# A change to a kernel

A Trainium2 kernel in raw Bass for eight cores. Each change is traced through the code before it is run; then its result is given, and at the end why.

## The inputs

From the reference program:

~~~python
kernel_name = 'mk_xattn_ffn_d2_seqx_r8_0dd54a'
~~~

The reference program's inputs, by name, type and shape, before any split over the cores:

~~~text
x: float32 [8, 256, 256]
ctx_2048: float32 [8, 64, 256]
L0_xattn_ln_w: float32 [256]
L0_xattn_ln_b: float32 [256]
L0_xattn_wq: float32 [2048, 256]
L0_xattn_wq_scale: float32 []
L0_xattn_q_in_scale: float32 [256]
L0_xattn_wqx: float32 [2048, 256]
L0_xattn_wqx_scale: float32 []
L0_xattn_qx_in_scale: float32 [256]
L0_xattn_wk: float32 [1024, 256]
L0_xattn_wk_scale: float32 []
L0_xattn_k_in_scale: float32 [256]
L0_xattn_wv: float32 [1024, 256]
L0_xattn_wv_scale: float32 []
L0_xattn_v_in_scale: float32 [256]
L0_xattn_w_kv_x: float32 [2048, 256]
L0_xattn_qln_w: float32 [128]
L0_xattn_qln_b: float32 [128]
L0_xattn_kln_w: float32 [128]
L0_xattn_kln_b: float32 [128]
L0_xattn_qxln_w: float32 [128]
L0_xattn_qxln_b: float32 [128]
L0_xattn_kxln_w: float32 [128]
L0_xattn_kxln_b: float32 [128]
L0_xattn_wproj: float32 [256, 4096]
L0_xattn_proj_w_scale: float32 []
L0_xattn_proj_in_scale: float32 []
L0_xattn_proj_smooth: float32 [4096]
L0_ffn_expert_bias: float32 [8]
L0_ffn_gate_w: float32 [8, 256]
L0_ffn_w1: float32 [8, 128, 256]
L0_ffn_w2: float32 [8, 256, 128]
L0_ffn_w3: float32 [8, 128, 256]
L0_ffn_sw1: float32 [128, 256]
L0_ffn_sw2: float32 [256, 128]
L0_ffn_sw3: float32 [128, 256]
L1_xattn_wq: float32 [256, 256]
L1_xattn_bq: float32 [256]
L1_xattn_wkv: float32 [512, 256]
L1_xattn_bkv: float32 [512]
L1_xattn_wp: float32 [256, 256]
L1_xattn_bp: float32 [256]
L1_ffn_select_weight: float32 [8, 256, 8]
L1_ffn_select_mean_diff: float32 [8, 256]
L1_ffn_imp_center: float32 [8]
L1_ffn_imp_slope: float32 [8]
L1_ffn_lora_update: float32 [8, 256, 8]
L1_ffn_lora_degen: float32 [8, 256, 8]
L1_ffn_bias_w: float32 [8, 256]
L1_ffn_debias_w: float32 [8, 256]
~~~

## The kernel

This version passes the check below. Parts that the changes do not touch are left out, as marked.

~~~python
import concourse.bass as bass
from concourse import mybir
from contextlib import ExitStack
import numpy as np
F32 = mybir.dt.float32
F32R = mybir.dt.float32r
BF16 = mybir.dt.bfloat16
F16 = mybir.dt.float16
U16 = mybir.dt.uint16
U32 = mybir.dt.uint32
ALU = mybir.AluOpType
ACT = mybir.ActivationFunctionType
AX = mybir.AxisListType
CORES = 8
B, S, SC, D, HD = 1, 256, 64, 256, 128
G, NH = 8, 16
KT = D // 128
TT = S // 128
# ... lines 19 to 21 left out
HEAD_SCALE = 1.0 / float(np.sqrt(HD))
Q_IN, QX_IN, K_IN, V_IN = range(4)
PARAMS = KT * 6 + 6 + 8 + 2 * NH
FP8_SHIFT = 2.0 ** 8
FP8_TOP = FP8_MAX / FP8_SHIFT
# ... lines 27 to 30 left out
    def tick(self, instruction):
        self.count += 1
        return instruction.then_inc(self.semaphore, 1)
    def settle(self):
        self.engine.wait_ge(self.semaphore, self.count)
# ... lines 36 to 46 left out
def attention_layer0(nc, sem, sb, early_sb, ps, P, work, w_q, xs_parts, x, ctxT, x1, x1_ready, ident, minus_half,
# ... lines 48 to 51 left out
    KINDS = (K_IN, Q_IN, QX_IN, V_IN)
    K_BANKS, CK_BANK, V_BANK, CV_BANKS = ((2, 3), (6, 7)), 4, 5, (5, 4)
    CHUNK = 512
# ... lines 55 to 57 left out
    vin = params[:, 0:KT * 6].rearrange("p (t n) -> p t n", t=KT)
    sca, vec, smooth = (params[:, first:first + n] for first, n in ((KT * 6, 6), (KT * 6 + 6, 8), (KT * 6 + 14, 2 * NH)))
    inv_smooth = sb("inv_smooth", [128, 2 * NH])
    inv_in = sb("inv_in", [128, 4, KT])
    in_scale = sb("in_scale", [128, 4, KT])
    in_affine = sb("in_affine", [128, 4, KT, 2])
    out_scale = sb("out_scale", [128, 1])
    q_affine = sb("q_affine", [128, 2, 2])
# ... lines 66 to 69 left out
    xs_hi, xs_lo = xs_parts[:, 0], xs_parts[:, 1]
# ... lines 71 to 96 left out
    w_kv = early_sb("w_kv", [128, 2, 2, KT, CHUNK], F32R)
    w_kvx = early_sb("w_kvx", [128, 2, 2, KT, CHUNK])
    z = early_sb("z", [128, TT, D])
    y_in = early_sb("y_in", [128, 4, KT * S], BF16)
    clipped_in = early_sb("clipped_in", [128, 2, KT * S], F16)
    xq = early_sb("xq", [128, 2, KT, S], F16)
    k_stats = early_sb("k_stats", [128, 2, TT, HALF_G, 3])
    k_var = early_sb("k_var", [128, 2, TT, HALF_G])
    k_norm = early_sb("k_norm", [128, TT, NG])
    kx_stats = early_sb("kx_stats", [2 * SC, HALF_G, 3])
    kx_norm = early_sb("kx_norm", [2 * SC, CHUNK])
    ps_q, ps_s = ps[:, 0:2], ps[:, 2:4]
    ps_pxT = ps[:, 4, 0:128]
    ps_pT = ps[:, 5].rearrange("p (k s) -> p k s", k=TT)
    ps_o = [(ps[:, own, 0:S], ps[:, cross, at:at + S]) for own, cross, at in (*[(6, 6, S)] * PAIR, (0, 1, 0), (6, 1, 0))]
    ps_out = ps[:, 7].rearrange("p (t d) -> p t d", t=TT)
    ps_zT = [ps[:, b, 0:S] for b in (5, 4)]
    ps_kx = ps[0:2 * SC, CK_BANK]
    def semaphores(names):
        return [sem("a0_" + name) for name in names.split()]
    (params_in, ctx_in, w_kx_in, w_vx_in, w_k0_in, w_k1_in, w_v0_in, w_v1_in, w_out_in, x_in, consts_ready,
     scales_ready, exp_warmed, blocks_zeroed) = semaphores(
# ... lines 119 to 126 stand in the diff
                                      "kT0_ready kT1_ready v_done v0_ready v1_ready")
    (kx_done, kx_var_ready, kx_rstd_ready, kx_shift_ready, kx_norm_ready, kxT_done, kxT_ready,
     vx_ready) = semaphores("kx_done kx_var_ready kx_rstd_ready kx_shift_ready kx_norm_ready kxT_done kxT_ready "
                            "vx_ready")
    (q_raw_ready, q_var_ready, q_rstd_ready, q_shift_ready, q_norm0_ready, q_norm1_ready, qT_done) = semaphores(
        "q_raw_ready q_var_ready q_rstd_ready q_shift_ready q_norm0_ready q_norm1_ready qT_done")
    (scores_done, top_ready, exp_ready, p_ready, pT_done, pT_ready, pv_done, y_ready, cat_ready,
     out_done, pxT_ready, y_cross_ready) = semaphores(
         "scores_done top_ready exp_ready p_ready pT_done pT_ready pv_done y_ready cat_ready out_done pxT_ready "
         "y_cross_ready")
    dve_order, pool_order = semaphores("dve_order pool_order")
    def head(i):
        return 0 <= i < NH
    def scored(step):
        return {-2: 0, -1: -1}.get(step, step + 1)
    def group_at(step, ahead):
        g, odd = divmod(step + ahead, 2)
        return g if not odd and 0 <= g < G else None
    def raws_done(g):
        return TT * g
    def context_in(which, loaded):
        for half in range(2):
            nc.sync.dma_start(w_kvx[:, which, half].rearrange("p t n -> p (t n)"), P["w_kvx"][which, half]
                              ).then_inc(loaded, 16)
# ... lines 151 to 156 stand in the diff
        context_in(1, w_vx_in)
    def gpsimd(pool, beside):
        pool_ticks = Ticks(pool, pool_order)
        tick, settle = pool_ticks.tick, pool_ticks.settle
        def keys_or_values_in(which, half, loaded):
            nc.gpsimd.dma_start(w_kv[:, which, half].rearrange("p t n -> p (t n)"), P["w_kv"][which, half]
                                ).then_inc(loaded, 16)
        def queries_in(g):
            nc.gpsimd.dma_start(w_q[:, g].rearrange("p t n -> p (t n)"), P["w_q"][g]).then_inc(w_q_in[g], 16)
        def output_in():
            nc.gpsimd.dma_start(w_out[:].rearrange("p c n -> p (c n)"), P["w_out"]).then_inc(w_out_in, 16)
        def power(var, out, var_ready, value, ready):
            pool.wait_ge(var_ready, value)
            rows, columns = out.shape
            nc.gpsimd.tensor_tensor(out, var, minus_half[0:rows, 0:columns], ALU.pow).then_inc(ready, 1)
        def keys_power(half):
            power(k_var[:, half].rearrange("p t g -> p (t g)"), k_rstd[:, half].rearrange("p t g -> p (t g)"),
                  k_var_ready, half + 1, k_rstd_ready)
        def queries_power(g):
            wait(pool, q_norm0_ready, g)
            power(q_var[:].rearrange("p t j -> p (t j)"), q_rstd[:].rearrange("p t j -> p (t j)"),
                  q_var_ready, g + 1, q_rstd_ready)
        def queries_normalised(g):
            pool.wait_ge(q_shift_ready, g + 1)
            wait(pool, qT_done, 2 * g)
            for j in range(4):
                cols = slice(j * HD, (j + 1) * HD)
                last = nc.gpsimd.tensor_scalar(q_norm[:, 0, cols], q_raw[:, g % 2, 0, cols], q_rstd[:, 0, j:j + 1],
                                               q_shift[:, j:j + 1], ALU.mult, ALU.add)
# ... lines 186 to 188 left out
        keys_or_values_in(0, 0, w_k0_in)
# ... lines 190 to 193 left out
        keys_or_values_in(0, 1, w_k1_in)
        nc.gpsimd.memset(vx[:], 0.0).then_inc(blocks_zeroed, 1)
        pool.wait_ge(consts_ready, 2)
        power(mv[:, :, 1], rstd[:], x_var_ready, 1, x_rstd_ready)
        keys_or_values_in(1, 0, w_v0_in)
        keys_or_values_in(1, 1, w_v1_in)
        for g in range(1, 4):
            queries_in(g)
        keys_power(0)
        queries_power(0)
        power(kx_var[:], kx_rstd[:], kx_var_ready, 1, kx_rstd_ready)
        queries_in(4)
        output_in()
        keys_power(1)
        for g in range(5, G):
            queries_in(g)
        for n in STEPS:
            if (g := group_at(n, 4)) is not None:
                queries_power(g)
            if (g := group_at(n, 4)) is not None:
                queries_normalised(g)
            beside(n)
    def scalar(act):
# ... lines 217 to 223 stand in the diff
        def input_high(i):
            act.wait_ge(xq_ready, i + 1)
            for kt in range(KT if i else 1):
                last = nc.scalar.activation(xs_hi[:, KINDS[i], kt, :], xq[:, i % 2, kt, :], ACT.Copy,
                                            scale=in_scale[:, KINDS[i], kt:kt + 1])
            last.then_inc(xs_hi_ready, 1)
        def context_normalised():
            act.wait_ge(kx_shift_ready, 1)
            act.wait_ge(kx_rstd_ready, 1)
            for j in range(HALF_G):
                cols = slice(j * HD, (j + 1) * HD)
                last = nc.scalar.activation(kx_norm[:, cols], ps_kx[:, cols], ACT.Identity, scale=kx_rstd[:, j:j + 1],
                                            bias=kx_shift[:, j:j + 1])
            last.then_inc(kx_norm_ready, 1)
        def context_values_out(c):
            act.wait_ge(vx_done, c + 1)
            act.wait_ge(blocks_zeroed, 1)
            for t in range(TT):
                keys = slice(t * SC, (t + 1) * SC)
                last = nc.scalar.activation(vx[keys, t, c * CHUNK:(c + 1) * CHUNK], ps[keys, CV_BANKS[c]], ACT.Copy)
            last.then_inc(vx_ready, 1)
        def keys_normalised(half):
            act.wait_ge(k_shift_ready, half + 1)
            for j in range(HALF_G):
                at = half * CHUNK + j * HD
                last = nc.scalar.activation(k_norm[:, 0, at:at + HD], ps[:, K_BANKS[half][0], j * HD:(j + 1) * HD],
                                            ACT.Identity, scale=k_rstd[:, half, 0, j:j + 1],
                                            bias=k_shift[:, half, j:j + 1])
            last.then_inc(k_norm0_ready, 1)
        def keys_out(half):
            act.wait_ge(kT_done, 2 * half + 1)
            first = half * HALF_G
            nc.scalar.activation(kT[:, first:first + 2].rearrange("p g s -> p (g s)"), ps[:, K_BANKS[half][0]],
                                 ACT.Identity, scale=vec[:, 2:3], bias=vec[:, 3:4]).then_inc(kT0_ready, 1)
        def values_out(half):
            act.wait_ge(v_done, 2 * half + 1)
            nc.scalar.activation(v[:, 0, half * CHUNK:(half + 1) * CHUNK], ps[:, V_BANK], ACT.Copy
                                 ).then_inc(v0_ready, 1)
        def first_queries_normalised():
            act.wait_ge(q_shift_ready, 1)
            for j in range(4):
                cols = slice(j * HD, (j + 1) * HD)
# ... lines 266 to 271 stand in the diff
                                 bias=q_affine[:, 0, 1:2]).then_inc(qT_ready, 1)
        def queries_raw(g):
            for t in range(TT):
                act.wait_ge(q_done, TT * g + t + 1)
                wait(act, (q_norm0_ready, q_norm1_ready)[t], g - 1)
                nc.scalar.activation(q_raw[:, g % 2, t, :], ps_q[:, t, :], ACT.Copy).then_inc(q_raw_ready, 1)
        def queries_out(g):
            for kind in range(2):
                act.wait_ge(qT_done, 2 * g + kind + 1)
                wait(act, scores_done, TT * (2 * g - 2))
                nc.scalar.activation(qT[:, g % 2, kind, :], ps_q[:, kind, :], ACT.Identity,
                                     scale=q_affine[:, kind, 0:1], bias=q_affine[:, kind, 1:2]).then_inc(qT_ready, 1)
        def exponential(i, t):
            s = i % 2
            act.wait_ge(top_ready, TT * i + t + 1)
            nc.scalar.activation(p[:, s, t], ps_s[:, t, 0:S], ACT.Exp, bias=top[:, s, t, 0:1],
                                 accum_out=total[:, s, t, 0:1])
            nc.scalar.activation(px[:, s, t], ps_s[:, t, S:S + SC], ACT.Exp, bias=top[:, s, t, 1:2],
                                 accum_out=total[:, s, t, 1:2]).then_inc(exp_ready, 1)
        def exponentials(i):
            wait(act, pT_done, i - 1)
# ... lines 293 to 297 left out
            nc.scalar.activation(pT[:, i % 2], ps_pT, ACT.Copy)
            nc.scalar.activation(pxT[:, i % 2], ps_pxT, ACT.Copy).then_inc(pT_ready, 1)
        def pair_probabilities_out(i):
            act.wait_ge(pT_done, i + 1)
            wait(act, pv_done, i - 1)
            nc.scalar.activation(pT[:, i % 2], ps_pT, ACT.Copy).then_inc(pT_ready, 1)
        def over_smooth(i):
            act.wait_ge(pv_done, i + 1)
            wait(act, cat_ready, i - 1)
            for part in range(2):
                c = part * NH + i
                last = nc.scalar.activation(y[:, i % 2, part * S:(part + 1) * S], ps_o[i][part], ACT.Copy,
                                            scale=inv_smooth[:, c:c + 1])
            last.then_inc(y_ready, 1)
        def pair_over_smooth(i):
            act.wait_ge(pv_done, i + 1)
            wait(act, cat_ready, i - 1)
            for j in range(TT):
                rows = slice(j * 128, (j + 1) * 128)
                last = nc.scalar.activation(y[:, i % 2, rows], ps_o[i][0][:, rows], ACT.Copy,
                                            scale=inv_smooth[:, PAIR + j:PAIR + j + 1])
# ... lines 319 to 329 stand in the diff
        input_high(2)
        input_scaled(3)
        input_high(3)
        keys_normalised(0)
        first_queries_normalised()
        values_out(0)
        context_normalised()
        keys_out(0)
        first_queries_out()
        for n in STEPS:
            if n == -2:
                exponentials(0)
                values_out(1)
                keys_normalised(1)
                queries_raw(1)
                keys_out(1)
                context_values_out(0)
            if n == -1:
                queries_raw(2)
                context_values_out(1)
            if (g := group_at(n, 5)) is not None and n >= 0:
# ... lines 351 to 355 left out
            if head(n - 1):
                over_smooth(n - 1)
            if head(n):
                probabilities_out(n)
        exponential(PAIR + 1, 0)
        pair_probabilities_out(PAIR)
        exponential(PAIR + 1, 1)
        over_smooth(PAIR - 1)
        pair_over_smooth(PAIR)
        pair_probabilities_out(PAIR + 1)
        pair_over_smooth(PAIR + 1)
    def vector(dve, beside):
        ticks = Ticks(dve, dve_order)
        tick, settle = ticks.tick, ticks.settle
        def input_parameters():
            for kind in range(4):
                tick(nc.vector.tensor_scalar(inv_in[:, kind, :], vin[:, :, 2 + kind], FP8_SHIFT, None, ALU.mult))
            settle()
            tick(nc.vector.reciprocal(inv_in[:], inv_in[:]))
            settle()
# ... lines 376 to 395 stand in the diff
            settle()
            for t in range(TT):
                tick(nc.vector.bn_aggr(mv[:, t, :], stats[:, t, :]))
            settle()
            nc.vector.tensor_scalar(mv[:, :, 1], mv[:, :, 1], 1.0 + EPS, EPS * EPS, ALU.mult, ALU.add
                                    ).then_inc(x_var_ready, 1)
        def normalised():
            dve.wait_ge(x_rstd_ready, 1)
            for t in range(TT):
                last = nc.vector.tensor_scalar(z[:, t, :], x[:, t, :], mv[:, t, 0:1], rstd[:, t:t + 1],
                                               ALU.subtract, ALU.mult)
            last.then_inc(z_ready, 1)
        def fp8_rounded(values, clipped, out):
            tick(nc.vector.tensor_scalar(clipped, values, FP8_TOP, -FP8_TOP, ALU.min, ALU.max))
            settle()
# ... lines 411 to 427 stand in the diff
            fp8_rounded(y_in[:, i], clipped_in[:, i % 2], xq[:, i % 2].rearrange("p k s -> p (k s)")
                        ).then_inc(xq_ready, 1)
# ... lines 430 to 436 stand in the diff
                    in1=xs_hi[:, KINDS[i], kt, :].bitcast(F32), op0=ALU.mult, op1=ALU.subtract)
            last.then_inc(xs_ready, 1)
        def pair_statistics(stats, src):
            tick(nc.vector.bn_stats(stats.rearrange("p a n -> p (a n)"), src.rearrange("p (a f) -> p f a", a=2)))
        def variances(var, stats, ready):
            settle()
            nc.vector.tensor_scalar(var, stats, 1.0 / HD, EPS, ALU.mult, ALU.add).then_inc(ready, 1)
        def key_statistics(half, t):
            dve.wait_ge(k_done, 2 * half + t + 1)
            for j in range(0, HALF_G, 2):
                pair_statistics(k_stats[:, half, t, j:j + 2], ps[:, K_BANKS[half][t], j * HD:(j + 2) * HD])
        def key_variances(half):
            variances(k_var[:, half].rearrange("p t g -> p (t g)"),
                      k_stats[:, half].rearrange("p t g n -> p (t g) n")[:, :, 2], k_var_ready)
        def key_shifts(half):
            dve.wait_ge(k_rstd_ready, half + 1)
            nc.vector.scalar_tensor_tensor(out=k_shift[:, half], in0=k_stats[:, half, 0, :, 1], scalar=-1.0,
                                           in1=k_rstd[:, half, 0], op0=ALU.mult, op1=ALU.mult
                                           ).then_inc(k_shift_ready, 1)
        def keys_normalised(half):
            for j in range(HALF_G):
                at = half * CHUNK + j * HD
                last = nc.vector.tensor_scalar(k_norm[:, 1, at:at + HD], ps[:, K_BANKS[half][1], j * HD:(j + 1) * HD],
# ... lines 460 to 462 left out
        def keys_out(half):
            dve.wait_ge(kT_done, 2 * half + 2)
            first = half * HALF_G + 2
            nc.vector.tensor_scalar(kT[:, first:first + 2].rearrange("p g s -> p (g s)"), ps[:, K_BANKS[half][1]],
                                    vec[:, 2:3], vec[:, 3:4], ALU.mult, ALU.add).then_inc(kT1_ready, 1)
# ... lines 468 to 471 left out
            dve.wait_ge(kx_done, 1)
            for j in range(0, HALF_G, 2):
                pair_statistics(kx_stats[:, j:j + 2], ps_kx[:, j * HD:(j + 2) * HD])
            variances(kx_var[:], kx_stats[:, :, 2], kx_var_ready)
        def context_shifts():
            dve.wait_ge(kx_rstd_ready, 1)
            nc.vector.scalar_tensor_tensor(out=kx_shift[:], in0=kx_stats[:, :, 1], scalar=-1.0, in1=kx_rstd[:],
                                           op0=ALU.mult, op1=ALU.mult).then_inc(kx_shift_ready, 1)
        def context_keys_out():
            dve.wait_ge(kxT_done, 1)
            nc.vector.tensor_scalar(kxT[:].rearrange("p g a s -> p (g a s)"), ps[:, CK_BANK], vec[:, 6:7], vec[:, 7:8],
                                    ALU.mult, ALU.add).then_inc(kxT_ready, 1)
        def first_query_statistics(t):
            dve.wait_ge(q_done, t + 1)
            for j in range(0, 4, 2):
                pair_statistics(q_stats[:, t, j:j + 2], ps_q[:, t, j * HD:(j + 2) * HD])
        def first_queries_normalised():
            for j in range(4):
                cols = slice(j * HD, (j + 1) * HD)
                last = nc.vector.tensor_scalar(q_norm[:, 1, cols], ps_q[:, 1, cols], q_stats[:, 1, j, 1:2],
# ... lines 492 to 497 stand in the diff
        def query_statistics(g):
            for t in range(TT):
                dve.wait_ge(q_raw_ready, raws_done(g - 1) + t + 1)
                wait(dve, q_norm1_ready, g)
                for j in range(0, 4, 2):
                    pair_statistics(q_stats[:, t, j:j + 2], q_raw[:, g % 2, t, j * HD:(j + 2) * HD])
        def query_variances():
            variances(q_var[:], q_stats[:, :, :, 2], q_var_ready)
        def query_shifts(g):
            dve.wait_ge(q_rstd_ready, g + 1)
            wait(dve, q_norm0_ready, g)
            nc.vector.scalar_tensor_tensor(out=q_shift[:], in0=q_stats[:, 0, :, 1], scalar=-1.0, in1=q_rstd[:, 0, :],
                                           op0=ALU.mult, op1=ALU.mult).then_inc(q_shift_ready, 1)
        def queries_normalised(g):
            wait(dve, qT_done, 2 * g)
            for j in range(4):
                cols = slice(j * HD, (j + 1) * HD)
                last = nc.vector.tensor_scalar(q_norm[:, 1, cols], q_raw[:, g % 2, 1, cols], q_stats[:, 1, j, 1:2],
                                               q_rstd[:, 1, j:j + 1], ALU.subtract, ALU.mult)
            last.then_inc(q_norm1_ready, 1)
# ... lines 518 to 538 left out
        def pair_cross_over_smooth(i):
            dve.wait_ge(pv_done, i + 1)
            dve.wait_ge(cat_ready, i - 1)
            for j in range(TT):
                rows, c = slice(j * 128, (j + 1) * 128), NH + PAIR + j
                last = nc.vector.tensor_scalar(y[:, i % 2, S + j * 128:S + (j + 1) * 128], ps_o[i][1][:, rows],
                                               inv_smooth[:, c:c + 1], None, ALU.mult)
            last.then_inc(y_cross_ready, 1)
        def output_rounded(i):
            s = i % 2
            dve.wait_ge(y_ready, i + 1)
            wait(dve, y_cross_ready, i - PAIR + 1)
            wait(dve, out_done, i - CAT_SLOTS + 1)
            fp8_rounded(y[:, s], clipped[:, s], cat[:, i % CAT_SLOTS].rearrange("p i s -> p (i s)")
                        ).then_inc(cat_ready, 1)
        def result(t):
            dve.wait_ge(out_done, PAIR + t + 1)
            nc.vector.scalar_tensor_tensor(out=x1[:, t], in0=ps_out[:, t], scalar=out_scale[:, 0:1], in1=x[:, t],
                                           op0=ALU.mult, op1=ALU.add).then_inc(x1_ready, 1)
        dve.wait_ge(x_in, 16)
        statistics(x)
# ... lines 560 to 566 stand in the diff
        input_rounded(1)
        input_low(0)
        input_rounded(2)
        input_low(1)
        key_statistics(0, 0)
        input_low(2)
# ... lines 573 to 578 stand in the diff
        first_query_statistics(1)
        query_variances()
        keys_normalised(0)
        context_statistics()
        query_shifts(0)
        first_queries_normalised()
        context_shifts()
        keys_out(0)
        first_queries_out()
        values_out(0)
        context_keys_out()
        for t in range(TT):
            key_statistics(1, t)
        key_variances(1)
        for n in STEPS:
            if head(scored(n)):
                tops(scored(n))
            if (g := group_at(n, 4)) is not None and g != 1:
                query_variances()
            if n == -2:
# ... lines 599 to 614 left out
            if (g := group_at(n, 4)) is not None and g != 1:
                query_shifts(g)
                queries_normalised(g)
            beside(n)
        tops(PAIR + 1)
        pair_cross_out(PAIR)
        output_rounded(PAIR - 2)
        probability(PAIR + 1, 0)
        beside(PAIR)
        probability(PAIR + 1, 1)
        pair_cross_over_smooth(PAIR)
        output_rounded(PAIR - 1)
        output_rounded(PAIR)
        pair_cross_out(PAIR + 1)
        def second_pair_scaled():
            pair_cross_over_smooth(PAIR + 1)
        def second_pair_rounded():
            output_rounded(PAIR + 1)
        return result, second_pair_scaled, second_pair_rounded
    def tensor(pe, beside):
# ... lines 635 to 640 stand in the diff
                    last = nc.tensor.transpose(ps_zT[kt][:, t * 128:(t + 1) * 128], z[:, t, kt * 128:(kt + 1) * 128],
                                               ident[:])
            last.then_inc(zT_done, 1)
        def linear(out, kind, t, w, done):
            rows = slice(t * 128, (t + 1) * 128)
            for kt in range(KT):
                for n, part in enumerate((xs_hi, xs_lo)):
                    last = nc.tensor.matmul(out, part[:, kind, kt, rows], w[:, kt], start=kt + n == 0,
                                            stop=kt + n == KT)
            if done:
                last.then_inc(done, 1)
        def context_keys():
            pe.wait_ge(ctx_in, 16)
            pe.wait_ge(w_kx_in, 32)
            pe.wait_ge(y_in_ready, len(KINDS))
            for kt in range(KT):
                for c in range(2):
                    last = nc.tensor.matmul(ps[c * SC:(c + 1) * SC, CK_BANK], ctxT[:, kt, 0],
                                            w_kvx[:, 0, c, kt], start=kt == 0, stop=kt == KT - 1,
                                            skip_group_check=True)
            last.then_inc(kx_done, 1)
        def context_keys_transposed():
            pe.wait_ge(kx_norm_ready, 1)
            for j in range(HALF_G):
                last = nc.tensor.transpose(ps[:, CK_BANK, j * 2 * SC:(j + 1) * 2 * SC],
                                           kx_norm[:, j * HD:(j + 1) * HD], ident[:])
            last.then_inc(kxT_done, 1)
        def context_values(c):
            pe.wait_ge((v1_ready, kxT_ready)[c], (2, 1)[c])
            pe.wait_ge(w_vx_in, 32)
            for kt in range(KT):
# ... lines 672 to 682 stand in the diff
            for i in range(2):
                for gg in range(2):
                    for t in range(TT):
                        g = half * HALF_G + 2 * i + gg
                        last = nc.tensor.transpose(ps[:, K_BANKS[half][i], gg * S + t * 128:gg * S + (t + 1) * 128],
                                                   k_norm[:, t, g * HD:(g + 1) * HD], ident[:])
                last.then_inc(kT_done, 1)
        def values(t, half):
            pe.wait_ge((w_v0_in, w_v1_in)[half], 16)
            pe.wait_ge(xs_ready, KINDS.index(V_IN) + 1)
            if t:
                pe.wait_ge(v0_ready, half + 1)
            elif half:
                pe.wait_ge(v1_ready, half)
            linear(ps[:, V_BANK], V_IN, t, w_kv[:, 1, half], v_done)
        def queries(g):
            pe.wait_ge(w_q_in[g], 16)
            wait(pe, q_raw_ready, raws_done(g - 1))
            wait(pe, qT_ready, 2 if g == 1 else 2 * g - 2)
            places = [(n, t) for t in range(TT) for n in range(2)]
            for n, t in places if g else sorted(places):
                kind, cols = (Q_IN, QX_IN)[n], slice(n * 2 * HD, (n + 1) * 2 * HD)
                pe.wait_ge(xs_ready, KINDS.index(kind) + 1)
                linear(ps_q[:, t, cols], kind, t, w_q[:, g, :, cols], q_done if n else None)
        def queries_transposed(g):
# ... lines 708 to 711 left out
            for kind in range(2):
                for h in range(2):
                    for t in range(TT):
                        col = (2 * kind + h) * HD
                        last = nc.tensor.transpose(ps_q[:, kind, h * S + t * 128:h * S + (t + 1) * 128],
# ... lines 717 to 759 left out
                                        stop=True)
            last.then_inc(pv_done, 1)
        def projected(i):
            pe.wait_ge(cat_ready, i + 1)
            if i == 0:
                pe.wait_ge(w_out_in, 16)
            for part in range(2):
                for t in range(TT):
                    last = nc.tensor.matmul(ps_out[:, t, :], cat[:, i % CAT_SLOTS, part, t * 128:(t + 1) * 128],
                                            w_out[:, part * NH + i, :], start=i + part + t == 0, stop=False,
                                            skip_group_check=True)
            last.then_inc(out_done, 1)
        def pair_projected(i):
            t = i - PAIR
            pe.wait_ge(cat_ready, i + 1)
            wait(pe, x1_ready, t)
            for part in range(2):
                for j in range(TT):
                    last = nc.tensor.matmul(ps_out[:, t, :], cat[:, i % CAT_SLOTS, part, j * 128:(j + 1) * 128],
                                            w_out[:, part * NH + PAIR + j, :], start=False,
                                            stop=part + j == TT, skip_group_check=True)
# ... lines 781 to 789 stand in the diff
        queries_transposed(0)
        values(1, 0)
        context_keys_transposed()
        for n in STEPS:
            if n == -2:
                scores(0)
                values(0, 1)
                queries(1)
                values(1, 1)
                keys_transposed(1)
                context_values(0)
                queries(2)
                context_values(1)
            if n >= 0 and head(scored(n)):
                scores(scored(n))
            if head(n - 1):
                values_weighted(n - 1)
            if head(n):
                probabilities_transposed(n)
            if head(n - PROJECTED_LATER):
                projected(n - PROJECTED_LATER)
# ... lines 811 to 830 left out
def row_tile_layers(nc, sem, sb, ps, P, work, w_q, xs_parts, ctx2T, x1, x1_ready, ident, minus_half, freed, freed_at,
# ... lines 832 to 841 left out
    HALF = D // OT * SC // DH
# ... lines 843 to 885 left out
    half = sb("half", [128, TT, NE])
# ... lines 887 to 896 left out
    w_kv = sb("w_kv", [128, KT, 2 * D])
# ... lines 898 to 945 left out
    def semaphores(prefix, names):
        return [sem(prefix + name) for name in names.split()]
    (moe_in, a1_in, f1_in, consts_ready, padding_made, masks_made, w_whole_ready, diag_ready, own_ready, kk_done, kk_ready, vv_done,
     wT_done, wT_ready, scales_done, wp_scale_ready, bq_over_ready, k_blocks_ready, v_blocks_ready,
     late_order) = semaphores(
        "late_", "moe_in a1_in f1_in consts_ready padding_made masks_made w_whole_ready diag_ready own_ready kk_done kk_ready vv_done "
        "wT_done wT_ready scales_done wp_scale_ready bq_over_ready k_blocks_ready v_blocks_ready order")
    (m_var_ready, m_rstd_ready, z_ready, zT_done, zT_ready, logits_done, m_exp_ready, chosen_ready, up_high_in,
     up_low_ready, zT_high_ready, zT_low_ready, up_done, th_ready,
     h_ready, hT_done, hT_ready, down_done, x2_ready) = semaphores(
        "m_", "var_ready rstd_ready z_ready zT_done zT_ready logits_done exp_ready chosen_ready up_high_in "
        "up_low_ready zT_high_ready zT_low_ready up_done th_ready "
        "h_ready hT_done hT_ready down_done x2_ready")
    (a_var_ready, a_rstd_ready, inv_ready, inv_diag_ready, whole_ready, wholeT_done, xT_ready, q_done, qT_ready, scores_done, shifted_ready,
     a_exp_ready, pT_done, pT_ready, pT_beside_ready, o_done, o_whole_ready, oT_done, oqT_ready, out_done, biased_ready,
     x3_ready) = semaphores(
        "a1_", "var_ready rstd_ready inv_ready inv_diag_ready whole_ready wholeT_done xT_ready q_done qT_ready scores_done shifted_ready "
        "exp_ready pT_done pT_ready pT_beside_ready o_done o_whole_ready oT_done oqT_ready out_done biased_ready x3_ready")
    (f_var_ready, f_rstd_ready, rows_ready, rowsT_done, rowsT_ready, zz_ready, dots_done, norm_ready, sq_ready,
     arg_ready, f_exp_ready, f_chosen_ready, cT_done, cT_ready, back_done, twice_ready, result_ready) = semaphores(
# ... lines 966 to 981 left out
    def sync(sp):
        def by_rows(name):
            return P[name].rearrange("(t p) n -> p t n", p=128)
        sp.wait_ge(freed, freed_at)
        for dst, src in ((gate_w[:], by_rows("gate_w")), (gate_b[:], P["gate_b"].partition_broadcast(128))):
            sp.dma_start(dst, src).then_inc(moe_in, 16)
        for dst, src in ((w_raw[:, 0], by_rows("a1_wq")), (w_raw[:, 1], by_rows("a1_wp")), (w_kv[:], by_rows("a1_wkv")),
# ... lines 989 to 991 left out
            sp.dma_start(dst, src).then_inc(a1_in, 16)
        for dst, src in ((w_f[:], by_rows("f1_w")), (debias[:], by_rows("f1_debias")),
                         (center[:], P["f1_center"].partition_broadcast(128)),
                         (slope[:], P["f1_slope"].partition_broadcast(128))):
            sp.dma_start(dst, src).then_inc(f1_in, 16)
        for dst, src in ((up[:].rearrange("p e t n -> p (e t n)"), P["up"]),
                         (down[:].rearrange("p e n -> p (e n)"), P["down"])):
            sp.dma_start(dst, src).then_inc(moe_in, 16)
        sp.wait_ge(padding_made, 1)
        sp.dma_start(back[0:BACK], P["f1_back"]).then_inc(f1_in, 16)
        for t in range(TT):
            sp.wait_ge(result_ready, t + 1)
            sp.dma_start(out.rearrange("(p t) d -> p t d", p=128)[:, t], scaled[:, t]).then_inc(out_stored, 16)
        sp.wait_ge(out_stored, 16 * TT)
    def gpsimd(pool):
# ... lines 1007 to 1041 left out
        def biased(t):
            pool.wait_ge(x2_ready, t + 1)
            pool.wait_ge(a1_in, A1_IN)
            nc.gpsimd.tensor_tensor(x2_biased[:, t], x2[:, t], bp_rows[:], ALU.add).then_inc(biased_ready, 1)
        def twice_kept(t):
            pool.wait_ge(rows_ready, TT)
            nc.gpsimd.tensor_tensor(twice[:, t], x3[:, t], rows[:, t], ALU.add).then_inc(twice_ready, 1)
# ... lines 1049 to 1071 left out
    def scalar(act):
# ... lines 1073 to 1086 left out
        def rows_out(t):
            act.wait_ge(zT_done, t + 1)
# ... lines 1089 to 1119 left out
        def exponentials(t, ot):
            act.wait_ge(shifted_ready, OT * t + ot + 1)
            part = p[:, t, ot * HALF:(ot + 1) * HALF]
            nc.scalar.activation(part, part, ACT.Exp, scale=x_soft[:, t:t + 1]).then_inc(a_exp_ready, 1)
# ... lines 1124 to 1188 left out
    def vector(dve):
        ticks = Ticks(dve, late_order)
        tick, settle = ticks.tick, ticks.settle
        def weights_whole(w):
# ... lines 1193 to 1200 left out
            for i in range(OT):
                last = nc.vector.tensor_scalar(w_raw[:, w, i], w_raw[:, w, i], w_inv[:, w, i:i + 1], NEAREST, ALU.mult,
                                               ALU.add)
# ... lines 1204 to 1224 left out
        def value_blocks():
            dve.wait_ge(vv_done, 1)
            tick(nc.vector.tensor_tensor(values[:], ps[:, VV_BANK, 0:D], bv_rows[:], ALU.add))
# ... lines 1228 to 1244 left out
        def variance_ready(layer, t, ready):
            settle()
            nc.vector.tensor_scalar(mv[:, layer, t, 1:2], mv[:, layer, t, 1:2], EPS, None, ALU.add).then_inc(ready, 1)
# ... lines 1248 to 1262 left out
        def router_scores(t):
            dve.wait_ge(m_exp_ready, t + 1)
            tick(nc.vector.tensor_scalar(score[:, t], score[:, t], 1.0, None, ALU.add))
# ... lines 1266 to 1268 left out
            tick(nc.vector.tensor_tensor(choice[:, t], score[:, t], gate_b[:], ALU.add))
# ... lines 1270 to 1276 left out
        def expert_weights(t):
# ... lines 1278 to 1280 left out
            tick(nc.vector.scalar_tensor_tensor(out=chosen[:, t], in0=number[:], scalar=best_no[:, t, 1:2],
                                                in1=chosen[:, t], op0=ALU.is_equal, op1=ALU.add))
# ... lines 1283 to 1288 left out
        def hidden(u):
            t, e, s = unit(u)
            dve.wait_ge(th_ready, u + 1)
            tick(nc.vector.scalar_tensor_tensor(out=gated[:, s], in0=th[:, s], scalar=1.0, in1=ps[:, up_bank(u), 0:HID],
                                                op0=ALU.add, op1=ALU.mult))
# ... lines 1294 to 1298 left out
        def experts_added(t):
            dve.wait_ge(down_done, NE * (t + 1))
            nc.vector.tensor_tensor(x2[:, t], ps[:, SUM_BANKS[t], 0:D], x1[:, t], ALU.add).then_inc(x2_ready, 1)
# ... lines 1302 to 1307 left out
        def rows_whole(t):
# ... lines 1309 to 1318 left out
            nc.vector.tensor_scalar(centered[:, t], centered[:, t], x_step[:, t:t + 1], NEAREST, ALU.mult, ALU.add
# ... lines 1320 to 1334 left out
        def output_whole(t):
# ... lines 1336 to 1349 left out
            nc.vector.tensor_scalar(o[:, t], o[:, t], o_inv[:, t:t + 1], NEAREST, ALU.mult, ALU.add
# ... lines 1351 to 1356 left out
        def attention_added(t):
            dve.wait_ge(biased_ready, t + 1)
            settle()
            nc.vector.tensor_tensor(x3[:, t], scaled[:, t], x2_biased[:, t], ALU.add).then_inc(x3_ready, 1)
# ... lines 1361 to 1374 left out
        def gate_arguments():
            dve.wait_ge(zz_ready, TT)
            dve.wait_ge(dots_done, TT)
            nc.vector.scalar_tensor_tensor(out=norm[:], in0=products[:, :, NS:NS + N], scalar=-2.0,
                                           in1=spread(zz[:], [128, TT, N]), op0=ALU.mult, op1=ALU.add
# ... lines 1380 to 1386 left out
            tick(nc.vector.tensor_reduce(f_score[:], sq[:].rearrange("p t (n s) -> p t n s", s=SEL), AX.X, ALU.add))
# ... lines 1388 to 1391 left out
        def adapter_chosen():
            dve.wait_ge(f_exp_ready, 1)
            tick(nc.vector.tensor_scalar(f_score[:], f_score[:], 1.0, None, ALU.add))
# ... lines 1395 to 1431 left out
        def beside(step):
            if step in UP_LOW_STEPS:
                i = UP_LOW_STEPS.index(step)
                up_lows(i, i + 1)
            if step in WHOLE_STEPS:
                weights_whole(WHOLE_STEPS.index(step))
# ... lines 1438 to 1441 left out
        def layers(first_layers_result, second_pair_scaled, second_pair_rounded):
# ... lines 1443 to 1445 left out
            normalised(0, 0, x1, z, m_rstd_ready, z_ready)
# ... lines 1447 to 1453 left out
            for u in range(UNITS):
# ... lines 1455 to 1457 left out
                if u == 1:
                    normalised(0, 1, x1, z, m_rstd_ready, z_ready)
# ... lines 1460 to 1496 left out
    def tensor(pe):
# ... lines 1498 to 1503 left out
        def context_keys():
            pe.wait_ge(a1_in, A1_IN)
            for ot in range(OT):
                for kt in range(KT):
                    last = nc.tensor.matmul(ps[:, KK_BANK, ot * SC:(ot + 1) * SC],
                                            w_kv[:, kt, ot * 128:(ot + 1) * 128], ctx2T[:, kt, 0], start=kt == 0,
                                            stop=kt == KT - 1)
            last.then_inc(kk_done, 1)
        def context_values():
            for kt in range(KT):
                last = nc.tensor.matmul(ps[:, VV_BANK, 0:D], ctx2T[:, kt].rearrange("p a s -> p (a s)"),
                                        w_kv[:, kt, D:2 * D], start=kt == 0, stop=kt == KT - 1)
# ... lines 1516 to 1534 left out
        def rows_transposed(t):
            pe.wait_ge(z_ready, t + 1)
            wait(pe, m_exp_ready, t)
            tile_transposed(bank(0), z[:, t], zT_done)
# ... lines 1539 to 1543 left out
        def expert_up(u):
# ... lines 1545 to 1553 left out
            for kt in range(KT):
                for n, (rows_part, up_part) in enumerate(parts):
# ... lines 1556 to 1719 left out
def megakernel(nc, P, out):
    sem = nc.alloc_semaphore
    out_stored = sem("out_stored")
    with nc.cleanup_on_exit(), ExitStack() as kept:
# ... lines 1724 to 1730 left out
        ps = kept.enter_context(nc.psum_tensor("ps", [128, 8, 512], F32))
# ... lines 1732 to 1748 left out
        def _(sp):
            attention0.sync(sp)
            late.sync(sp)
# ... lines 1752 to 1771 left out
def kernel(**inputs):
# ... lines 1773 to 1787 left out
    laid = {
        "w_q": by_partitions(np.concatenate([a0(n).T.reshape(D, G, 2 * HD) for n in ("wq", "wqx")], axis=2)
                             ).transpose(2, 0, 1, 3).reshape(G, 128, -1),
        "w_kv": np.stack([by_chunks(a0(n).T) for n in ("wk", "wv")]),
# ... lines 1792 to 1824 left out
    P = {name[3:]: nc.dram_tensor(name, a.shape, F32, kind="ExternalInput").ap() for name, a in cores[0].items()}
    out = nc.dram_tensor("out", (B, S, D), F32, kind="ExternalOutput").ap()
# ... lines 1827 to 1829 left out
~~~

## The check

Each version is built for the chip and then run in the instruction-level simulator with its race detector on. The run must end, and the outputs must be finite and agree with the reference within bounds. A version can fail by a data race, a semaphore race, a deadlock, NaN or inf, wrong values, a read of memory that it has not written, or a refusal by the build. The simulator fills memory that was never written with NaN and refuses most reads of bytes that still belong to an earlier tile.

## Change 1, to the kernel above

~~~diff
--- before.py
+++ after.py
@@ -119,8 +119,8 @@
         "params_in ctx_in w_kx_in w_vx_in w_k0_in w_k1_in w_v0_in w_v1_in w_out_in x_in consts_ready scales_ready "
         "exp_warmed blocks_zeroed")
     w_q_in = [sem(f"a0_w_q{g}_in") for g in range(G)]
-    (x_var_ready, x_rstd_ready, z_ready, zT_done, affine_ready, y_in_ready, y_half_ready, xq_ready, xs_hi_ready,
-     xs_ready) = semaphores("x_var_ready x_rstd_ready z_ready zT_done affine_ready y_in_ready y_half_ready xq_ready xs_hi_ready "
+    (x_var_ready, x_rstd_ready, z_ready, zT_done, in_params_ready, y_in_ready, first_half_ready, xq_ready, xs_hi_ready,
+     xs_ready) = semaphores("x_var_ready x_rstd_ready z_ready zT_done in_params_ready y_in_ready first_half_ready xq_ready xs_hi_ready "
                             "xs_ready")
     (k_done, k_var_ready, k_rstd_ready, k_shift_ready, k_norm0_ready, k_norm1_ready, kT_done, kT0_ready, kT1_ready, v_done,
      v0_ready, v1_ready) = semaphores("k_done k_var_ready k_rstd_ready k_shift_ready k_norm0_ready k_norm1_ready kT_done "
@@ -151,6 +151,7 @@
     def sync(sp):
         sp.dma_start(x[:], P["x"][0].rearrange("(p t) d -> p t d", p=128)).then_inc(x_in, 16)
         sp.dma_start(params[:], P["params"]).then_inc(params_in, 16)
+        sp.wait_ge(x_in, 16)
         sp.dma_start(ctxT[:].rearrange("p t a s -> p (t a s)"), P["ctxT"]).then_inc(ctx_in, 16)
         context_in(0, w_kx_in)
         sp.wait_ge(w_v0_in, 16)
@@ -217,7 +218,7 @@
         def input_scaled(i):
             for kt in range(KT if i else 1):
                 if kt:
-                    act.wait_ge(y_half_ready, 1)
+                    act.wait_ge(first_half_ready, 1)
                 last = nc.scalar.activation(y_in[:, i, kt * S:(kt + 1) * S], ps_zT[kt], ACT.Identity,
                                             scale=in_affine[:, KINDS[i], kt, 0:1], bias=in_affine[:, KINDS[i], kt, 1:2])
             last.then_inc(y_in_ready, 1)
@@ -266,6 +267,7 @@
                 last = nc.scalar.activation(q_norm[:, 0, cols], ps_q[:, 0, cols], ACT.Identity,
                                             scale=q_rstd[:, 0, j:j + 1], bias=q_shift[:, j:j + 1])
             last.then_inc(q_norm0_ready, 1)
+            act.wait_ge(scales_ready, 1)
         def first_queries_out():
             act.wait_ge(qT_done, 1)
             nc.scalar.activation(qT[:, 0, 0, :], ps_q[:, 0, :], ACT.Identity, scale=q_affine[:, 0, 0:1],
@@ -319,11 +321,11 @@
             last.then_inc(y_ready, 1)
         act.wait_ge(consts_ready, 1)
         nc.scalar.activation(exp_warm[:], minus_half[:, 0:1], ACT.Exp).then_inc(exp_warmed, 1)
-        act.wait_ge(affine_ready, 1)
+        act.wait_ge(in_params_ready, 1)
         act.wait_ge(zT_done, 1)
         input_scaled(0)
         input_scaled(1)
-        act.wait_ge(scales_ready, 1)
+        act.wait_ge(in_params_ready, 2)
         input_high(0)
         input_scaled(2)
         input_high(1)
@@ -376,20 +378,21 @@
             for i, kind in enumerate(KINDS):
                 last = nc.vector.tensor_tensor(in_affine[:, kind], vin[:, :, 0:2],
                                                spread(inv_in[:, kind], [128, KT, 2]), ALU.mult)
-            last.then_inc(affine_ready, 1)
+            last.then_inc(in_params_ready, 1)
+        def input_scales():
+            for kind in range(4):
+                last = nc.vector.tensor_scalar(in_scale[:, kind, :], vin[:, :, 2 + kind], sca[:, kind:kind + 1],
+                                               FP8_SHIFT, ALU.mult, ALU.mult)
+            last.then_inc(in_params_ready, 1)
         def parameters():
-            for kind in range(4):
-                tick(nc.vector.tensor_scalar(in_scale[:, kind, :], vin[:, :, 2 + kind], sca[:, kind:kind + 1], FP8_SHIFT,
-                                             ALU.mult, ALU.mult))
             tick(nc.vector.tensor_scalar(inv_smooth[:], smooth, FP8_SHIFT, None, ALU.mult))
             tick(nc.vector.tensor_scalar(out_scale[:], sca[:, 4:5], sca[:, 5:6], FP8_SHIFT, ALU.mult, ALU.mult))
             settle()
             tick(nc.vector.reciprocal(inv_smooth[:], inv_smooth[:]))
-            for kind in range(2):
-                tick(nc.vector.tensor_scalar(q_affine[:, kind, :], vec[:, 4 * kind:4 * kind + 2], HEAD_SCALE, None,
-                                             ALU.mult))
-            settle()
-            nc.vector.tensor_copy(in_scale[:, 0, 0:1], in_scale[:, 0, 0:1]).then_inc(scales_ready, 1)
+            tick(nc.vector.tensor_scalar(q_affine[:, 0, :], vec[:, 0:2], HEAD_SCALE, None, ALU.mult))
+            settle()
+            nc.vector.tensor_scalar(q_affine[:, 1, :], vec[:, 4:6], HEAD_SCALE, None, ALU.mult
+                                    ).then_inc(scales_ready, 1)
         def statistics(src):
             for t in range(TT):
                 tick(nc.vector.bn_stats(stats[:, t, :], src[:, t, :]))
@@ -411,17 +414,18 @@
             return nc.vector.tensor_scalar(out.bitcast(U16), clipped.bitcast(U16), FP8_TIES, FP8_TIES, ALU.add,
                                            ALU.subtract)
         def first_input_scaled():
-            dve.wait_ge(affine_ready, 1)
+            dve.wait_ge(in_params_ready, 1)
             dve.wait_ge(zT_done, 1)
             kind, kt = KINDS[0], 1
             nc.vector.tensor_scalar(y_in[:, 0, kt * S:(kt + 1) * S], ps_zT[kt], in_affine[:, kind, kt, 0:1],
-                                    in_affine[:, kind, kt, 1:2], ALU.mult, ALU.add).then_inc(y_half_ready, 1)
-            dve.wait_ge(y_half_ready, 1)
+                                    in_affine[:, kind, kt, 1:2], ALU.mult, ALU.add).then_inc(first_half_ready, 1)
+            dve.wait_ge(first_half_ready, 1)
         def first_input_high():
             dve.wait_ge(xq_ready, 1)
+            dve.wait_ge(in_params_ready, 2)
             kind, kt = KINDS[0], 1
-            tick(nc.vector.tensor_scalar(xs_hi[:, kind, kt, :], xq[:, 0, kt, :], in_scale[:, kind, kt:kt + 1], None,
-                                         ALU.mult))
+            nc.vector.tensor_scalar(xs_hi[:, kind, kt, :], xq[:, 0, kt, :], in_scale[:, kind, kt:kt + 1], None,
+                                    ALU.mult).then_inc(first_half_ready, 1)
         def input_rounded(i):
             dve.wait_ge(y_in_ready, i + 1)
             wait(dve, xs_ready, i - 1)
@@ -430,7 +434,7 @@
         def input_low(i):
             dve.wait_ge(xs_hi_ready, i + 1)
             if i == 0:
-                settle()
+                dve.wait_ge(first_half_ready, 2)
             for kt in range(KT):
                 last = nc.vector.scalar_tensor_tensor(
                     out=xs_lo[:, KINDS[i], kt, :], in0=xq[:, i % 2, kt, :], scalar=in_scale[:, KINDS[i], kt:kt + 1],
@@ -492,6 +496,7 @@
                                                q_rstd[:, 1, j:j + 1], ALU.subtract, ALU.mult)
             last.then_inc(q_norm1_ready, 1)
         def first_queries_out():
+            dve.wait_ge(scales_ready, 1)
             dve.wait_ge(qT_done, 2)
             nc.vector.tensor_scalar(qT[:, 0, 1, :], ps_q[:, 1, :], q_affine[:, 1, 0:1], q_affine[:, 1, 1:2], ALU.mult,
                                     ALU.add).then_inc(qT_ready, 1)
@@ -560,7 +565,7 @@
         dve.wait_ge(params_in, 16)
         input_parameters()
         normalised()
-        parameters()
+        input_scales()
         first_input_scaled()
         input_rounded(0)
         first_input_high()
@@ -573,6 +578,7 @@
         input_rounded(3)
         key_statistics(0, 1)
         key_variances(0)
+        parameters()
         first_query_statistics(0)
         input_low(3)
         key_shifts(0)
@@ -635,6 +641,18 @@
         def rows_transposed():
             pe.wait_ge(consts_ready, 2)
             keep_busy(nc, ps[:, 0], ident, 11)
+        def first_keys():
+            pe.wait_ge(w_k0_in, 16)
+            pe.wait_ge(xs_hi_ready, 1)
+            pe.wait_ge(first_half_ready, 2)
+            for t in range(TT):
+                for n, part in enumerate((xs_hi, xs_lo)):
+                    if n:
+                        pe.wait_ge(xs_ready, 1)
+                    for kt in range(KT):
+                        last = nc.tensor.matmul(ps[:, K_BANKS[0][t]], part[:, K_IN, kt, t * 128:(t + 1) * 128],
+                                                w_kv[:, 0, 0, kt], start=kt + n == 0, stop=kt + n == KT)
+                last.then_inc(k_done, 1)
             pe.wait_ge(z_ready, 1)
             for t in range(TT):
                 for kt in range(KT):
@@ -672,11 +690,10 @@
                 last = nc.tensor.matmul(ps[:, CV_BANKS[c]], ctxT[:, kt].rearrange("p a s -> p (a s)"),
                                         w_kvx[:, 1, c, kt], start=kt == 0, stop=kt == KT - 1)
             last.then_inc(vx_done, 1)
-        def keys(half):
-            pe.wait_ge((w_k0_in, w_k1_in)[half], 16)
-            pe.wait_ge(xs_ready, KINDS.index(K_IN) + 1)
-            for t in range(TT):
-                linear(ps[:, K_BANKS[half][t]], K_IN, t, w_kv[:, 0, half], k_done)
+        def second_keys():
+            pe.wait_ge(w_k1_in, 16)
+            for t in range(TT):
+                linear(ps[:, K_BANKS[1][t]], K_IN, t, w_kv[:, 0, 1], k_done)
         def keys_transposed(half):
             pe.wait_ge(k_norm0_ready, half + 1)
             pe.wait_ge(k_norm1_ready, half + 1)
@@ -781,9 +798,9 @@
             last.then_inc(out_done, 1)
         rows_transposed()
         keep_busy(nc, ps[:, 0], ident, 13)
-        keys(0)
+        first_keys()
         queries(0)
-        keys(1)
+        second_keys()
         context_keys()
         values(0, 0)
         keys_transposed(0)
~~~

### Trace

1. The hunks, in order.
- Semaphores: `affine_ready` becomes `in_params_ready`, `y_half_ready` becomes `first_half_ready`.
- `sync`: `sp.wait_ge(x_in, 16)` is added before the `ctxT` load.
- ACT `input_scaled`: the renamed wait for the second half.
- ACT `first_queries_normalised`: `act.wait_ge(scales_ready, 1)` is added at its end, ahead of the `q_affine` read.
- ACT main line: waits on `in_params_ready` 1, then 2, in place of `affine_ready` and `scales_ready`.
- DVE `parameters`: split into `input_scales` (writes `in_scale`) and `parameters` (writes `inv_smooth`, `out_scale`, `q_affine`).
- DVE `first_input_scaled` and `first_input_high`: both count on `first_half_ready`.
- DVE `input_low`: waits on `first_half_ready` 2 instead of `settle()`.
- DVE `first_queries_out`: waits on `scales_ready`.
- DVE main line: `input_scales()` early, `parameters()` after `key_variances(0)`.
- PE: `first_keys` is put in beside `rows_transposed`; banks 2 and 3, `k_done`.
- PE: `keys` is replaced by `second_keys`; banks 6 and 7.
- PE main line: calls `first_keys()` and `second_keys()`.

2. The renames. The unpacked names and the string list agree in position: `in_params_ready` is fifth and `first_half_ready` seventh in both. Every printed use of the old names is edited. This closes.

3. The SP wait. `x_in` is incremented by 16 by the first load on the same queue, which needs nothing else. SP passes at 16 and goes on to `ctxT`. It closes by that load's own `then_inc(x_in, 16)`.

4. `in_params_ready`. `input_parameters` adds one after writing `in_affine`, and `input_scales` adds one after the last of its four `in_scale` writes. DVE issues them in that order, and the Trainium skill's PSUM page states that VectorE's queue is strict FIFO and that engine-attached updates fire on completion. ACT waits 1 before reading `in_affine` and 2 before `input_high(0)` reads `in_scale`. Could value 2 be met without the scales? Only these two increments exist in the printed lines, so it closes.

5. `first_half_ready`. `first_input_scaled` brings it to 1 after `y_in[:, 0, S:2S]`, and DVE waits for 1 before rounding. `first_input_high` brings it to 2 after `xs_hi[:, K_IN, 1, :]`, and `input_low(0)` waits for 2. The counter is raised only by DVE in order. The lost `tick`/`settle` pair is covered by that wait.

6. `scales_ready`. One increment now, on the `q_affine[:, 1]` write, after a `settle()` covering `q_affine[:, 0]`, `out_scale` and the `inv_smooth` reciprocal. ACT waits for it before `first_queries_out`, and everything later on ACT that reads `inv_smooth` follows. DVE waits for it in its own `first_queries_out`. These reads are ordered.

7. The PE insertion, with the indentation read literally. After the hunk:
`def rows_transposed():` holds `pe.wait_ge(consts_ready, 2)` and `keep_busy(nc, ps[:, 0], ident, 11)`, and then comes `def first_keys():` at the outer level. Its body is the new waits and matmul loop, and the next lines, unchanged and at function-body depth, are `pe.wait_ge(z_ready, 1)`, the loop of `nc.tensor.transpose(ps_zT[kt]...)` and `last.then_inc(zT_done, 1)`. So does the transpose part still belong to `rows_transposed`? A `def` at depth 8 ends the previous function, and the following depth-12 lines belong to `first_keys`. The four transposes and the only printed increment of `zT_done` are therefore issued at the end of `first_keys`.

8. PE's issue order in the main line: `rows_transposed()` issues the `consts_ready` wait and 11 busy matmuls; `keep_busy(..., 13)`; then `first_keys()`, which begins with `w_k0_in` 16, then `xs_hi_ready` 1, then `first_half_ready` 2. Only after both key tiles and the `xs_ready` 1 wait come the `z_ready` wait and the transposes.

9. Who raises `xs_hi_ready` to 1? ACT's `input_high(0)`. In front of it on ACT stand `act.wait_ge(in_params_ready, 1)` and `act.wait_ge(zT_done, 1)`, then `input_scaled(0)` and `input_scaled(1)`. `zT_done` is 0 at that point. Its increment sits behind PE's wait on `xs_hi_ready` 1. ACT waits at `zT_done` 1, PE waits at `xs_hi_ready` 1: a two-engine cycle.

10. Could another path break it? `first_half_ready` 1 comes from DVE's `first_input_scaled`, which also stands behind `dve.wait_ge(zT_done, 1)`, so it stays 0. `y_in_ready`, `xq_ready` and `xs_ready` are downstream of those. The late layer's `zT_done` is a separate semaphore made with prefix `m_`. The PE waits precede the transposes in program order; the skill allows TensorE only to pull weight loads ahead, not to pass a wait with matmuls. No timing choice opens the cycle.

11. The remaining PE places, briefly. In `first_keys` the flags are `start` at kt+n==0 and `stop` at n=1, kt=1, in banks 2 and 3 separately, so each tile's group is sound by itself. `second_keys` drops the `xs_ready` wait, but `first_keys` has waited for 1, which covers K_IN, index 0 of `KINDS`. `k_done` would count 1, 2, 3, 4 as before. None of this is reached.

12. Weighing. The new parameter counts all close. The placement of the transposes after the key waits is certain on every schedule: PE at `xs_hi_ready` ≥ 1 with value 0, ACT and DVE at `zT_done` ≥ 1 with value 0, and nothing else raises either. No earlier access in the changed code is unordered or unwritten. The forecast is a run that stops with all three engines waiting.

Verdict before the run: it deadlocks (chance of passing: 2 in 100).

### Result

The version deadlocked.

~~~text
DeadlockException: Deadlock detected!
simulate(): machine quiescent with 12 timeline(s) still parked — deadlock:
  Core 0: PE waits for ACT, ACT waits for PE.
  Core 0: PE is stuck at I-1780 (EventSemaphore, just before kernel.py:653): a0_xs_hi_ready (Sem135) is 0 and must be >= 1. ACT I-237 (Activation, kernel.py:228) would add 1, but comes 4 instructions after I-231, where ACT is stuck; 3 more instructions would add to it.
  Core 0: ACT is stuck at I-231 (Activation, kernel.py:222): a0_zT_done (Sem130) is 0 and must be >= 1. PE I-1795 (Matmult, kernel.py:659) would add 1, but comes 12 instructions after I-1780, where PE is stuck.
  Core 0: DVE is stuck at I-823 (TensorScalarPtr, kernel.py:420): a0_zT_done (Sem130) is 0 and must be >= 1. PE I-1795 (Matmult, kernel.py:659) would add 1, but comes 12 instructions after I-1780, where PE is stuck.
  Core 0: SP 
~~~

## Trying a fix

Steps 7 to 9 found this fault: `first_keys` was inserted inside `rows_transposed`, so it took over the four transposes. PE's wait at line 653 on `a0_xs_hi_ready` precedes I-1795, the `a0_zT_done` increment that ACT at I-231 and DVE at I-823 await. The SP line is cut off. The repair returns the transposes to `rows_transposed` and defines `first_keys` after it.

~~~diff
--- before.py
+++ after.py
@@ -642,4 +642,10 @@
             pe.wait_ge(consts_ready, 2)
             keep_busy(nc, ps[:, 0], ident, 11)
+            pe.wait_ge(z_ready, 1)
+            for t in range(TT):
+                for kt in range(KT):
+                    last = nc.tensor.transpose(ps_zT[kt][:, t * 128:(t + 1) * 128], z[:, t, kt * 128:(kt + 1) * 128],
+                                               ident[:])
+            last.then_inc(zT_done, 1)
         def first_keys():
             pe.wait_ge(w_k0_in, 16)
@@ -654,10 +660,4 @@
                                                 w_kv[:, 0, 0, kt], start=kt + n == 0, stop=kt + n == KT)
                 last.then_inc(k_done, 1)
-            pe.wait_ge(z_ready, 1)
-            for t in range(TT):
-                for kt in range(KT):
-                    last = nc.tensor.transpose(ps_zT[kt][:, t * 128:(t + 1) * 128], z[:, t, kt * 128:(kt + 1) * 128],
-                                               ident[:])
-            last.then_inc(zT_done, 1)
         def linear(out, kind, t, w, done):
             rows = slice(t * 128, (t + 1) * 128)
~~~

PE now raises `zT_done` before `first_keys` waits, so ACT and DVE can fill `xs_hi` and `xs_lo`. The key matmuls, their waits and their flags stay as the change wrote them. The remaining risk is a race hidden by the early stop, in the split parameters or the new counts. `first_half_ready` 2 follows DVE's own wait for 1, and both `in_params_ready` increments come from DVE in order, so a pass is likely. Chance of passing: 90 in 100.

The patched version passed the check.

The run confirms that the cycle is gone and that no second fault lay behind it in the simulator; the patched version was not run on a chip. The patch cures the fault by position alone: it adds no wait, and the early key matmuls, the parameter split and the new counts all stay. Its two hunks are one move and were not tested apart. No other printed place shows a function inserted inside another. The try misplaces PE's wait: by the change's hunk header, line 653 is the key matmul, and the wait on `xs_hi_ready` is written at line 646; the message puts the wait just before line 653.

## Why change 1 failed

Each queue meets its waits in program order, so an increment that another engine needs may not stand behind a wait that can be satisfied only after that increment; the code and the message give this. Before the change, `rows_transposed` issued the transposes ahead of every key wait. A chip would hang too: the Trainium skill's page on debugging hangs names an unsatisfiable set of semaphore waits as a cause.

The trace in hindsight. Step 7 decided it by reading the indentation literally, and steps 8 to 10 followed the cycle to the stop that the message names. Recounted: four transposes (two `t`, two `kt`) and one increment of `zT_done`. The eight key matmuls plus those four transposes make 12, which equals the message's distance from I-1780 to I-1795 if the remaining waits are not counted as instructions of their own; the message does not itemise them. The patched version keeps the parameter split, the `in_params_ready` and `first_half_ready` counts and the SP wait, so the closures in steps 3 to 6 and 11 are borne out in the simulator. The body of `keep_busy` is left out; the finding did not rest on it.

To carry over. When a diff inserts a nested function, read the unchanged lines below it at their printed depth to see which function owns them now, then recheck which waits precede each increment that moved.
